# A change to a kernel

A Trainium2 kernel in raw Bass. Each change is traced through the code before it is run; then its result is given, and at the end why.

## The inputs

From the reference program:

~~~python
kernel_name = 'mk_xattn_ffn_d4_seqx_r8_4d8c52'
~~~

The reference program's inputs, by name, type and shape:

~~~text
x: float32 [2, 256, 128]
ctx_1024: float32 [2, 512, 128]
fside_BxS2_0: float32 [2, 512]
L0_xattn_w_out: float32 [128, 128]
L0_xattn_b_out: float32 [128]
L0_ffn_Wg: float32 [128, 8]
L0_ffn_alpha: float32 [8]
L0_ffn_ln_w: float32 [8, 128]
L0_ffn_ln_b: float32 [8, 128]
L0_ffn_fc1_w: float32 [8, 128, 512]
L0_ffn_fc1_b: float32 [8, 512]
L0_ffn_fc2_w: float32 [8, 512, 128]
L0_ffn_fc2_b: float32 [8, 128]
L1_xattn_Wq: float32 [128, 128]
L1_xattn_bq: float32 [128]
L1_xattn_Wk: float32 [128, 128]
L1_xattn_bk: float32 [128]
L1_xattn_Wv: float32 [128, 128]
L1_xattn_bv: float32 [128]
L1_xattn_Wo: float32 [128, 128]
L1_xattn_bo: float32 [128]
L1_ffn_index_b: int32 [256]
L1_ffn_index_t: int32 [256]
L1_ffn_sw1: float32 [64, 128]
L1_ffn_sb1: float32 [64]
L1_ffn_sw2: float32 [64, 128]
L1_ffn_sb2: float32 [64]
L1_ffn_sw3: float32 [128, 64]
L1_ffn_sb3: float32 [128]
L1_ffn_s_ln_g: float32 [64]
L1_ffn_s_ln_b: float32 [64]
L1_ffn_sg_w: float32 [1, 128]
L1_ffn_sg_b: float32 [1]
L1_ffn_eg_w: float32 [8, 128]
L1_ffn_eg_b: float32 [8]
L1_ffn_exp_bias: float32 [8]
L1_ffn_ew1: float32 [8, 64, 128]
L1_ffn_eb1: float32 [8, 64]
L1_ffn_ew2: float32 [8, 64, 128]
L1_ffn_eb2: float32 [8, 64]
L1_ffn_ew3: float32 [8, 128, 64]
L1_ffn_eb3: float32 [8, 128]
L1_ffn_sel_ln_g: float32 [64]
L1_ffn_sel_ln_b: float32 [64]
L2_xattn_Wq: float32 [128, 128]
L2_xattn_Wk: float32 [128, 128]
L2_xattn_Wv: float32 [128, 128]
L2_ffn_clip_x: float32 [1]
L2_ffn_clip_down: float32 [1]
L2_ffn_w_gate: float32 [352, 128]
L2_ffn_w_up: float32 [352, 128]
L2_ffn_w_down: float32 [128, 352]
L3_xattn_Wq: float32 [128, 16, 64]
L3_xattn_bq: float32 [16, 64]
L3_xattn_Wk: float32 [128, 16, 64]
L3_xattn_bk: float32 [16, 64]
L3_xattn_Wv: float32 [128, 16, 64]
L3_xattn_bv: float32 [16, 64]
L3_xattn_Wo: float32 [16, 64, 128]
L3_xattn_bo: float32 [128]
L3_ffn_ln1_w: float32 [128]
L3_ffn_ln2_w: float32 [128]
L3_ffn_wqkv: float32 [192, 128]
L3_ffn_wo: float32 [128, 128]
L3_ffn_gate_w: float32 [8, 128]
L3_ffn_w13: float32 [8, 512, 128]
L3_ffn_w2: float32 [8, 128, 256]
~~~

## The kernel

This version passes the check below. Parts that the changes do not touch are left out, as marked.

~~~python
from contextlib import ExitStack
import numpy as np
import concourse.bass as bass
from concourse import mybir
F32 = mybir.dt.float32
BF16 = mybir.dt.bfloat16
I32 = mybir.dt.int32
U32 = mybir.dt.uint32
ALU = mybir.AluOpType
ACT = mybir.ActivationFunctionType
AX_X = mybir.AxisListType.X
ABSMAX = bass.bass_isa.ReduceOp.absmax
P = 128
NT = 4
T = NT * P
B = 2
SQ = T // B
SK = 512
NK = B * SK
KT = NK // P
H = 16
HD = 8
# ... lines 23 to 28 stand in the diff
F0 = 512
H1 = 64
NU = E + 1
# ... lines 32 to 36 left out
EPS = 1e-5
ROUND = 1.5 * 2.0 ** 23
# ... lines 39 to 47 stand in the diff
W_C = dict(w12=NU * P, w3=5 * P)
W_D = dict(wg1=NU, wq2=P, wk2=P, wv2=P, wqkv=192, wo3f=P,
           gate3=E, wo3=8 * P)
def columns(widths):
    at, out = 0, {}
# ... lines 53 to 56 left out
def mega_kernel(nc, d, out_dram):
    ctx = ExitStack()
    with ctx:
        def sb(name, shape, dt=F32):
            return ctx.enter_context(nc.sbuf_tensor(name, shape, dt))
# ... lines 62 to 67 left out
        const_t, C = pack("const_t", CONST)
        cols_t, CB = pack("cols_t", COLS)
        rows_t, RB = pack("rows_t", ROWS)
        wa_t, WA = pack("wa_t", W_A)
        wb_t, WB = pack("wb_t", W_B)
        wd_t, WD = pack("wd_t", W_D)
        Kst = sb("Kst", [P, H, NK], BF16)
        Qst = sb("Qst", [P, H, T], BF16)
        REP = sb("REP", [P, 4 * H * PAD], BF16)
        REPv = REP[:, :].rearrange("p (t h r) -> p t h r", t=4, h=H)
        VX = sb("VX", [P, 8192])
        Vaug = VX[:, 0:4096].rearrange("p (k h w) -> p k h w", k=KT, h=H)
        w12 = VX[:, 4096:4096 + NU * P]
# ... lines 81 to 86 stand in the diff
        fc2 = FC[:, 4096:8192].rearrange("p (e c n) -> p e c n", e=E, c=4)
        Q3 = FC[:, 0:4096].rearrange("p (r t) -> p r t", r=8)
# ... lines 89 to 114 left out
        K4 = FC[:, 6144:7168].bitcast(BF16).rearrange("p (h t) -> p h t", h=KV3)
# ... lines 116 to 124 left out
        xn = sb("xn", [P, NT, P])
        scr = sb("scr", [P, 4 * T])
        lnT = scr[:, 0:T]
        zT = scr[:, T:2 * T]
        Onat = scr[:, 2 * T:3 * T].rearrange("p (t n) -> p t n", t=NT)
# ... lines 130 to 136 stand in the diff
        identb = sb("identb", [P, P], BF16)
        maskb = sb("maskb", [P, 2, P], BF16)
        onesel = sb("onesel", [P, 4, P], BF16)
# ... lines 140 to 148 left out
        warmth = sb("warmth", [P, 2])
# ... lines 150 to 164 left out
        ps = ctx.enter_context(nc.psum_tensor("ps", [P, 8, 512], F32))
        def bank(b, n=1):
# ... lines 167 to 180 stand in the diff
            kv2_ready kv2_read q2_ready q2_read s2_ready nm2_ready p2_ready p2_turned pt2_ready
# ... lines 182 to 186 left out
            stored""".split()
        S = {n: sem(n) for n in names}
# ... lines 189 to 197 stand in the diff
        lots_till = []
        for n, (_, _, heads) in enumerate(tiles):
# ... lines 200 to 237 stand in the diff
            i.then_inc(done, 1)
        def spread_and_stack(eng, to_spread, to_stack):
            odd, done = (1, s.stack_act) if eng is nc.scalar else (0, s.stack_dve)
            def stack_lots(tile):
                for n, (tl, h0, nh) in enumerate(lots):
                    if tl == tile and n % 2 == odd:
                        eng.wait_ge(s.rep_turned, n + 1)
                        stack_copy(eng, n, tl, h0, nh).then_inc(done, 1)
            behind = list(to_stack)
            for n in to_spread:
                spread(eng, n)
                while behind and behind[0] <= n - 2:
# ... lines 250 to 255 stand in the diff
        LAG = 2
# ... lines 257 to 261 left out
        def pair3(n):
            g, c, qt = n // 4, n // 2 % 2, n % 2
            b, h0 = group_heads(2, g)
# ... lines 265 to 267 left out
        def add_expert(dve, e, count, b0, y_base=0):
# ... lines 269 to 272 left out
            for t in range(NT):
                i = dve.scalar_tensor_tensor(out=x[:, t, :], in0=y[:, t, :], scalar=comb[:, t, e:e + 1],
                                             in1=x[:, t, :], op0=ALU.mult, op1=ALU.add)
# ... lines 276 to 290 stand in the diff
            sp.dma_start(w12, d["w12"]).then_inc(s.ld_w12, 16)
            sp.dma_start(w3s, d["w3s"]).then_inc(s.ld_w3s, 16)
            sp.dma_start(b12, d["b12"]).then_inc(s.ld_b12, 16)
# ... lines 294 to 302 stand in the diff
            sp.dma_start(w2e, d["w2e"]).then_inc(s.ld_w2e, 16)
            sp.wait_ge(s.y_added, 2 * E)
            sp.dma_start(out_dram, x[:, :, :]).then_inc(s.stored, 16)
            sp.wait_ge(s.stored, 16)
        @block.gpsimd
        def _(pool):
            chain = [0]
            def link(ins):
# ... lines 311 to 341 stand in the diff
                link(pool.tensor_tensor(V3[:, k, :], V3[:, k, :], RB["bv3"], ALU.add))
                pool.tensor_scalar(V3[:, k, :], V3[:, k, :], CB["maskk"][:, k:k + 1], None, ALU.mult)\
# ... lines 344 to 368 left out
            rstd_of(9)
# ... lines 370 to 376 stand in the diff
        def _(act):
            def ln_out(k):
                act.wait_ge(s.xn_turned, TURNS.index(k) + 1)
                dst = zT if k == 2 else lnT
                if k in (9, 10):
                    w = CB["rms1"] if k == 9 else CB["rms2"]
                    act.activation(dst[:, :], bank(0), ACT.Copy, scale=w).then_inc(s.lnT_ready, 1)
                else:
                    act.copy(dst[:, :], bank(0)).then_inc(s.lnT_ready, 1)
            def attention(a):
                scale = SCALES[a]
                for step in range(G + 5):
                    g = step - 2
                    n_units = (UNIT[a + 1] - UNIT[a]) // G
                    for part in range(2):
                        if 0 <= g < G:
                            for u in range(part * n_units // 2, (part + 1) * n_units // 2):
                                n = UNIT[a] + g * n_units + u
                                act.wait_ge(s.st_ready, n + 1)
# ... lines 396 to 401 left out
                        if part == 0 and 0 <= step - 1 < G:
                            m = groups(a, step - 1)
# ... lines 404 to 411 stand in the diff
                        act.wait_ge(s.pv_ready, m + 1)
# ... lines 413 to 418 left out
            def queries3(r):
                act.wait_ge(s.q3_ready, r + 1)
                act.activation(Q3[:, r, :], bank(O_BANKS[r % 2]), ACT.Identity,
                               bias=bq3s[:, r:r + 1], scale=float(DH3) ** -0.5).then_inc(s.q3_out, 1)
            def attention3():
                for n in range(PAIRS3 + LAG):
                    m = n - LAG
                    for half in range(2):
# ... lines 427 to 436 left out
                        if n < PAIRS3:
# ... lines 438 to 441 left out
                            act.activation(P3[:, i % 8, :], bank(S_BANKS[n % 2][half]), ACT.Exp,
                                           bias=nm3[:, i % 8:i % 8 + 1],
# ... lines 444 to 446 left out
            def onat_out(n):
# ... lines 448 to 455 stand in the diff
            onat_out(0)
            act.wait_ge(s.ld_cols, 16)
# ... lines 458 to 461 left out
            for e in range(E):
                for c in range(4):
                    n = 4 * e + c
                    act.wait_ge(s.h_ready, n + 1)
                    if e >= 2:
# ... lines 467 to 479 stand in the diff
            ln_out(4)
            act.wait_ge(s.logit_ready, 2)
# ... lines 482 to 488 left out
            def values3(n0, n1):
                for n in range(n0, n1):
                    k, half = n // 2, n % 2
                    act.wait_ge(s.v3_ready, n + 1)
                    act.copy(V3[:, k, half * 512:(half + 1) * 512], bank(v3_bank(n))).then_inc(s.v3_act, 1)
# ... lines 494 to 501 left out
            act.activation(rstd[:, 0:NT * NU], ve[:, 0:NT * NU], ACT.Sqrt).then_inc(s.std1_ready, 1)
            values3(9, 12)
            for n in range(4):
# ... lines 505 to 507 left out
                act.copy(to, bank(6 + n % 2)).then_inc(s.kv2_read, 1)
# ... lines 509 to 541 left out
            act.copy(xqT[:, :], bankb(0)[:, 0:T]).then_inc(s.xqT_ready, 1)
# ... lines 543 to 554 left out
            queries3(1)
# ... lines 556 to 562 stand in the diff
            for e in range(E):
                for c in range(2):
                    act.wait_ge(s.h_ready, 4 * E + 4 * e + c + 1)
                    if 2 * e + c >= 2:
                        act.wait_ge(s.hd_ready, E + 2 * e + c - 1)
# ... lines 568 to 572 left out
        def _(dve):
            chain = [0]
            def link(ins):
                chain[0] += 1
                ins.then_inc(s.dve_done, 1)
                dve.wait_ge(s.dve_done, chain[0])
            told = {}
            def signal(ins, name):
                told[name] = told.get(name, 0) + 1
# ... lines 582 to 587 stand in the diff
                link(i)
                for t in range(NT):
                    i = dve.bn_aggr(mv[:, t, :], st6[:, t, :])
# ... lines 591 to 599 stand in the diff
                i.then_inc(s.xn_ready, 1)
            def rms_normalise(k):
                for t in range(NT):
                    i = dve.tensor_tensor_reduce(out=rest[:, t * P:(t + 1) * P], in0=x[:, t, :],
                                                 in1=x[:, t, :], scale=1.0 / P, scalar=0.0, op0=ALU.mult,
                                                 op1=ALU.add, accum_out=mv[:, t, 1:2])
                i.then_inc(s.var_ready, 1)
                dve.wait_ge(s.rstd_ready, k + 1)
# ... lines 608 to 619 stand in the diff
                signal(dve.tensor_copy(parts[:, 1, at:at + n], r), 'parts_ready')
                link(dve.tensor_tensor(r, r, parts[:, 1, at:at + n], ALU.subtract))
                signal(dve.tensor_copy(parts[:, 2, at:at + n], r), 'parts_ready')
# ... lines 623 to 723 left out
            def mix(j0, j1):
                for j, w in ((0, j0), (1, j1)):
                    i = dve.tensor_tensor(oh[:, j, :, :], oh[:, j, :, :],
# ... lines 727 to 751 stand in the diff
            project(0)
            normalise(1)
            dve.wait_ge(s.xn_ready, 2)
            normalise(2)
            dve.wait_ge(s.ld_cols, 16)
            dve.wait_ge(s.logit_ready, 1)
# ... lines 758 to 785 left out
            def hidden_input(e):
                if e >= 2:
# ... lines 788 to 830 stand in the diff
                i = dve.tensor_reduce(qs[:, 32 + 3 * m:35 + 3 * m],
# ... lines 832 to 840 left out
            dve.wait_ge(s.logit_ready, 2)
# ... lines 842 to 910 left out
                dve.tensor_scalar(ZT[:, r, :], bank(r), CB["gcol"][:, r:r + 1], None, ALU.mult)\
# ... lines 912 to 975 left out
            signal(dve.tensor_scalar(bq3s[:, :], CB["bq3"], float(DH3) ** -0.5, None, ALU.mult), 'bq3_ready')
# ... lines 977 to 985 left out
            dve.wait_ge(s.xn_ready, 9)
# ... lines 987 to 991 left out
            for pair in range(2):
# ... lines 993 to 1008 left out
                link(dve.tensor_tensor(q2, q2, qrot[:, 2 * pair:2 * pair + 2, :], ALU.add))
# ... lines 1010 to 1017 stand in the diff
            dve.wait_ge(s.xn_ready, 11)
            link(dve.tensor_tensor(x_f, x_f, zT, ALU.add))
            def route():
                dve.wait_ge(s.logit_ready, 3)
# ... lines 1022 to 1037 left out
            for e in range(E):
                for c in range(2):
# ... lines 1040 to 1043 left out
                    dve.tensor_tensor(actT[:, e % 2, c, :], SG[:, c, :], bank(2 + c), ALU.mult)\
                        .then_inc(s.hd_ready, 1)
# ... lines 1046 to 1051 left out
        def _(pe):
            ident = C["ident"]
            def turn_xn(k):
                pe.wait_ge(s.xn_ready, k + 1)
                for t in range(NT):
                    i = pe.transpose(bank(0)[:, t * P:(t + 1) * P], xn[:, t, :], ident)
                i.then_inc(s.xn_turned, 1)
            def stack(tile_range):
                for n, (tl, h0, nh) in enumerate(lots):
                    if tl not in tile_range:
                        continue
# ... lines 1063 to 1076 stand in the diff
                    if n >= 2:
# ... lines 1078 to 1084 stand in the diff
                            o = bank(n % 2)[:, c * P:(c + 1) * P]
                            pe.matmul(o, Qst[0:PAD, h0 + c, b * SQ:b * SQ + P], K4[0:PAD, h0 // 4, b * SQ:b * SQ + P],
# ... lines 1087 to 1096 left out
            def scores_exp(a, g, part):
                b, h0 = group_heads(a, g)
                n_units = (UNIT[a + 1] - UNIT[a]) // G
                pe.wait_ge(s.mrow_ready, groups(a, g) + 1)
                for u in range(part * n_units // 4, (part + 1) * n_units // 4):
# ... lines 1102 to 1105 left out
                    if a < 2:
                        h = h0 + u
# ... lines 1108 to 1114 stand in the diff
                            ok = o[:, c * SQ:(c + 2) * SQ].rearrange("p (c q) -> p c q", c=2)
                            pe.matmul(ok, K4[0:PAD, h0 // 4, b * SQ:b * SQ + P],
                                      Qst[0:PAD, h0 + c:h0 + c + 2, b * SQ:(b + 1) * SQ], start=True, stop=False)
# ... lines 1118 to 1123 left out
                    else:
                        ok = o[:, 0:512].rearrange("p (c q) -> p c q", c=4)
# ... lines 1126 to 1132 left out
                    i.then_inc(s.st_ready, 1)
            def turn_max(a, g):
# ... lines 1135 to 1139 left out
                if n and (back >= 0 or g == 0):
                    pe.wait_ge(s.o_ready, a * G + back + 1 if g else a * G)
# ... lines 1142 to 1249 left out
            def project(n, a, w):
                pe.wait_ge(s.o_ready, (a + 1) * G)
# ... lines 1252 to 1258 left out
            def project3():
                for t in range(NT):
                    pe.wait_ge(s.o3_ready, G // 2 if t < 2 else G)
# ... lines 1262 to 1266 left out
            def values3(n0, n1):
                for n in range(n0, n1):
                    if n >= 3:
                        pe.wait_ge(s.v3_act, n - 2 if n < 14 else n - 1)
# ... lines 1271 to 1280 stand in the diff
            turn_xn(1)
# ... lines 1282 to 1285 left out
            i.then_inc(s.logit_ready, 1)
            turn_xn(2)
            pe.wait_ge(s.ld_cols, 16)
            pe.wait_ge(s.ld_fc1, 16)
            pe.wait_ge(s.ld_fc2, 16)
            pe.wait_ge(s.lnT_ready, 2)
            def expert_up(e):
                pe.wait_ge(s.hd_ready, e + 1)
# ... lines 1294 to 1298 left out
            def expert_down(e):
# ... lines 1300 to 1305 left out
                                      fc2[:, e, c, :], start=(c == 0), stop=(c == 3))
# ... lines 1307 to 1320 stand in the diff
                    pe.wait_ge(s.comb_ready, 1)
                    for t in range(NT):
                        i = pe.transpose(bank(7)[0:E, t * P:(t + 1) * P], comb[:, t, 0:E], ident)
# ... lines 1324 to 1348 stand in the diff
            pe.wait_ge(s.lnT_ready, 4)
# ... lines 1350 to 1355 left out
            i.then_inc(s.logit_ready, 1)
# ... lines 1357 to 1364 left out
            pe.wait_ge(s.comb_ready, 2)
            for t in range(NT):
                i = pe.transpose(bank(6)[0:NU, t * P:(t + 1) * P], comb[:, t, :], ident)
            i.then_inc(s.comb_turned, 1)
# ... lines 1369 to 1375 left out
            pe.wait_ge(s.combT_ready, 2)
# ... lines 1377 to 1486 left out
            for pair in range(2):
                for j in range(2):
                    t = 2 * pair + j
# ... lines 1490 to 1497 stand in the diff
            pe.wait_ge(s.lnT_ready, 8)
            pe.wait_ge(s.ld_w13, 16)
            pe.wait_ge(s.ld_w2e, 16)
            def up3(e):
                for c in range(4):
                    if e:
                        if c < 2:
                            pe.wait_ge(s.act_ready, 4 * E + 2 * (e - 1) + c + 1)
                        else:
                            pe.wait_ge(s.hd_ready, E + 2 * (e - 1) + c - 1)
                    pe.matmul(bank(c), w13[:, e, c * P:(c + 1) * P], lnT[:, :], start=True, stop=True)\
                        .then_inc(s.h_ready, 1)
            def down3(e):
                pe.wait_ge(s.hd_ready, E + 2 * e + 2)
# ... lines 1512 to 1522 left out
            i.then_inc(s.logit_ready, 1)
# ... lines 1524 to 1527 left out
def kernel(**inputs):
# ... lines 1529 to 1537 left out
    def row(v):
        return np.broadcast_to(v.reshape(1, -1), (P, v.size))
# ... lines 1540 to 1546 left out
    const = pack(CONST, dict(
        ident=np.eye(P, dtype=f32), mask_n=np.where(i[None, :] > i[:, None], f32(NEG), f32(0)),
        mask_t=np.where(i[:, None] > i[None, :], f32(NEG), f32(0)), cos=np.cos(angle), sin=np.sin(angle) * sign,
        tokpos=np.stack([i, i + P], 1).astype(f32), eidx=row(np.arange(E, dtype=f32))))
    sel = np.zeros((4 * NPART, H, NK), bfloat16)
    onesel = np.zeros((P, 4, P), bfloat16)
# ... lines 1553 to 1556 left out
    gcol = np.stack([np.concatenate([g, g])] * 4 + [np.concatenate([a["L1_ffn_s_ln_g"], np.ones(H1, f32)])], 1)
    bsel = np.zeros((P, 5, NU), f32)
    for u in range(NU):
        bsel[H1 * (u % 2):H1 * (u % 2 + 1), u // 2, u] = lb if u < E else a["L1_ffn_s_ln_b"]
# ... lines 1561 to 1571 stand in the diff
    b1 = np.concatenate([a["L1_ffn_eb1"], a["L1_ffn_sb1"][None]], 0)
# ... lines 1573 to 1612 left out
~~~

## The check

Each version is built for the chip and then run in the instruction-level simulator with its race detector on. The run must end, and the outputs must be finite and agree with the reference within bounds. A version can fail by a data race, a semaphore race, a deadlock, NaN or inf, wrong values, a read of memory that it has not written, or a refusal by the build. The simulator fills memory that was never written with NaN and refuses most reads of bytes that still belong to an earlier tile.

## Change 1, to the kernel above

~~~diff
--- before.py
+++ after.py
@@ -23,6 +23,9 @@
 NPART = 3
 PAD = 96
 MROW = PAD + 4 * NPART
+PROWS = NPART * HD
+MAXR = 4 * NPART
+ROWS_A = MAXR + NPART * PROWS
 VW = 32
 G = 8
 E = 8
@@ -39,9 +42,9 @@
 QMAX = 127.0
 NEG = -1e30
 CONST = dict(ident=P, mask_n=P, mask_t=P, cos=NT * HD, sin=NT * HD, tokpos=2, eidx=E)
-COLS = dict(ln0_w=E, ln0_b=E, fc1_b=E * 4, gcol=5, bq3=8, bk3=8, rms1=1, rms2=1, maskk=KT,
+COLS = dict(ln0_w=E, ln0_b=E, fc1_b=E * 4, gcol=5, bq3=8, bk3=8, rms1=1, rms2=1, bq1=1, bk1=1, maskk=KT,
             bsel=5 * NU, fc2_b=P, b9=P)
-ROWS = dict(bo0=P, alpha=E, bq1=P, bk1=P, bv1=P, bo1=P, gb=NU, ebias=E, bo3=P,
+ROWS = dict(bo0=P, alpha=E, bv1=P, bo1=P, gb=NU, ebias=E, bo3=P,
             clip=2, bv3=1024)
 W_A = dict(wo0=P, wg0=E)
 W_B = dict(wq1=P, wk1=P, wv1=P, wo1=P)
@@ -81,6 +84,8 @@
         b12 = VX[:, 5888:5888 + NU * P]
         w3s = VX[:, 5248:5248 + 5 * P].rearrange("p (u n) -> p u n", u=5)
         K3 = VX[:, :].rearrange("p (r k) -> p r k", r=8)
+        Kparts = REP[:, 0:NPART * NK].rearrange("p (i k) -> p i k", i=NPART)
+        Qparts = REP[:, NPART * NK:NPART * (NK + T)].rearrange("p (i t) -> p i t", i=NPART)
         V3 = Kst[:, :, :].rearrange("p h k -> p (h k)").bitcast(F32).rearrange("p (k n) -> p k n", k=KT)
         FC = sb("FC", [P, 8192])
         fc1 = FC[:, 0:4096].rearrange("p (e f) -> p e f", e=E)
@@ -130,7 +135,9 @@
         OT = scr[:, 3 * T:4 * T]
         P3 = Qst[:, :, :].rearrange("p h t -> p (h t)").bitcast(F32).rearrange("p (s k) -> p s k", s=8)
         OT3b = [OT3, scr[:, :].rearrange("p (r q) -> p r q", r=8)]
-        parts = sb("parts", [P, NPART, SK + SQ], BF16)
+        parts = sb("parts", [P, NPART, 640], BF16)
+        Kscr = nc.dram_tensor("k_rows", (PROWS, H, NK), BF16).ap()
+        Qscr = nc.dram_tensor("q_rows", (PROWS + 2 * HD, H, T), BF16).ap()
         rest = sb("rest", [P, T])
         ctxT = sb("ctxT", [P, NK])
         CTXN = PR[:, 0:1024].rearrange("p (k n) -> p k n", k=KT)
@@ -167,14 +174,16 @@
             return ps[:, b:b + n, :].rearrange("p b n -> p (b n)")
         def bankb(b):
             return ps[:, b, :].bitcast(BF16)
-        names = """ld_const ld_x ld_ctxT ld_ctx ld_cols ld_rows ld_sel ld_wa ld_wb ld_fc1 ld_fc2
+        names = """ld_const ld_x ld_ctxT ld_ctx ld_cols ld_rows ld_sel ld_onesel ld_wa ld_wb ld_fc1 ld_fc2
             ld_w12 ld_w3s ld_b12 ld_w2 ld_wd ld_w3 ld_idx ld_w13 ld_w2e
             dve_done pool_done setup_dve setup_pool
+            masks_ready k_split q_split k0_stored0 k0_stored1 q0_stored0 q0_stored1 k1_stored0 k1_stored1 q1_stored0 q1_stored1
+            k0_loaded0 k0_loaded1 q0_loaded0 q0_loaded1 k1_loaded0 k1_loaded1 q1_loaded0 q1_loaded1 rows_zero
             parts_ready rep_dve rep_act rep_pool rep_turned stack_dve stack_act
             var_ready rstd_ready xn_ready xn_turned lnT_ready
             smax_ready smax_read m_ready m_turned mrow_ready st_ready p_ready pv_ready ot_ready
             ot_turned o_ready onat_turned onatT_ready proj_ready x_ready
-            kv1_ready kv1_read logit_ready comb_ready comb_turned combT_ready hd_ready
+            k1_ready k1_read v1_ready v1_read logit_ready comb_ready comb_turned combT_ready hd_ready
             h_ready act_ready y_ready y_added gate_exp gate_diff
             u_ready hh_ready silu_ready c_ready sq_ready var1_ready std1_ready z_ready z_turned zT_dve zT_act
             b9_ready b9_read
@@ -189,9 +198,6 @@
         s = type("Sems", (), S)
         block = ctx.enter_context(nc.Block())
         tiles = []
-        for b in range(B):
-            tiles += [("k", t, H) for t in range(4 * b, 4 * b + 4)] + [("q", t, H) for t in range(2 * b, 2 * b + 2)]
-        tiles += [("k", t, H) for t in range(KT)] + [("Q", t, H) for t in range(NT)]
         for t in range(NT):
             tiles += [("4", t, KV3), ("r", t, H)]
         lots = []
@@ -200,38 +206,33 @@
             for h in range(0, heads, 8):
                 lots.append((n, h, min(8, heads)))
             lots_till.append(len(lots))
-        PARTS_TILL = [n for n in range(4) for _ in range(2 if n % 2 else 4)] + [*range(4, 12)] + [12] * 4 \
-            + [13] * 4 + [14] * 4
-        OLD_TILES = [0, 0, 4, 6] + [10] * 4 + [13, 14, 15, 16] + [20, 24, 24]
-        PHASE_TILES = [range(0, 12), range(12, 24), range(24, 32)]
+        ROPE_TILES = range(0, 8)
         def stacked(eng, till_tile):
             n = lots_till[till_tile]
             eng.wait_ge(s.stack_dve, (n + 1) // 2)
             eng.wait_ge(s.stack_act, n // 2)
         MAXB = [0, 64, 128, 128 + 24]
         UNIT = [0, 32, 64, 64 + 16]
-        TURNS = [1, 2, 3, 4, 5, 7, 9, 10]
-        K1 = range(12, 20)
-        K1_LOTS = range(24, 40)
+        TURNS = [0, 1, 2, 3, 4, 5, 7, 9, 10]
         def lot_bank(n):
-            return 6 + n % 2 if n in K1_LOTS else 3 + n % 4
+            return 3 + n % 4
         def groups(a, g):
             return a * G + g
         def stack_copy(eng, n, tl, h0, nh):
             kind, t, _ = tiles[tl]
-            dst = {"k": Kst, "q": Qst, "Q": Qst, "r": Qst, "4": K4}[kind]
+            dst = {"r": Qst, "4": K4}[kind]
             src = bankb(lot_bank(n))[0:PAD, 0:nh * P].rearrange("p (h t) -> p h t", h=nh)
             to = dst[0:PAD, h0:h0 + nh, t * P:(t + 1) * P]
             return eng.tensor_copy(to, src) if eng is nc.vector else eng.copy(to, src)
         def spread(eng, n):
             kind, t, heads = tiles[n]
             j, done = {nc.gpsimd: (0, s.rep_pool), nc.scalar: (1, s.rep_act), nc.vector: (2, s.rep_dve)}[eng]
-            at = {"k": P * (t % 4), "q": SK + P * (t % 2), "Q": P * t, "4": 160 * t + P, "r": 160 * t}[kind]
-            eng.wait_ge(s.parts_ready, NPART * PARTS_TILL[n] + j + 1)
+            at = {"4": 160 * t + P, "r": 160 * t}[kind]
+            eng.wait_ge(s.parts_ready, NPART * (n // 4) + j + 1)
             if n >= 4:
                 eng.wait_ge(s.rep_turned, lots_till[n - 4])
             v = REPv[:, n % 4, 0:heads, 0:72].rearrange("p h (i j c) -> p h i j c", i=3, j=3)
-            to = v[:, :, j, :, :] if kind in "qQr" else v[:, :, :, j, :]
+            to = v[:, :, j, :, :] if kind == "r" else v[:, :, :, j, :]
             src = parts[:, j, at:at + heads * HD].rearrange("p (h o c) -> p h o c", h=heads, o=1)\
                 .to_broadcast([P, heads, 3, HD])
             i = eng.copy(to, src) if eng is nc.scalar else eng.tensor_copy(to, src)
@@ -250,6 +251,7 @@
                     stack_lots(behind.pop(0))
             for tile in behind:
                 stack_lots(tile)
+        MROW0 = [0, 0, PAD]
         SCALES = [float(P) ** -0.5, float(HD) ** -0.5, float(HD) ** -0.5]
         PAIRS3 = H // 2 * 2 * B
         S_BANKS, T_BANKS, O_BANKS = ((0, 1), (2, 3)), (4, 5), (6, 7)
@@ -276,15 +278,45 @@
             i.then_inc(s.y_added, 1)
         @block.sync
         def _(sp):
+            def store_keys(phase, b):
+                for i in range(NPART):
+                    sp.wait_ge(s.k_split, NPART * (2 * phase + b) + i + 1)
+                    sp.dma_start(Kscr[HD * i:HD * (i + 1), :, b * SK:(b + 1) * SK].rearrange("c h k -> h c k"),
+                                 Kparts[:, i, b * SK:(b + 1) * SK]).then_inc(S[f"k{phase}_stored{b}"], 16)
+            def load_keys(phase, b):
+                sp.wait_ge(S[f"k{phase}_stored{b}"], 16 * NPART)
+                for a in range(NPART):
+                    sp.dma_start(Kst[MAXR + PROWS * a:MAXR + PROWS * (a + 1), :, b * SK:(b + 1) * SK],
+                                 Kscr[:, :, b * SK:(b + 1) * SK]).then_inc(S[f"k{phase}_loaded{b}"], 16)
+            def store_queries(phase, b):
+                for i in range(NPART):
+                    sp.wait_ge(s.q_split, NPART * (2 * phase + b) + i + 1)
+                    for at in ((i, i + NPART) if i < 2 else (i,)):
+                        sp.dma_start(Qscr[HD * at:HD * (at + 1), :, b * SQ:(b + 1) * SQ].rearrange("c h k -> h c k"),
+                                     Qparts[:, i, b * SQ:(b + 1) * SQ]).then_inc(S[f"q{phase}_stored{b}"], 16)
+            def load_queries(phase, b):
+                sp.wait_ge(S[f"q{phase}_stored{b}"], 16 * (NPART + 2))
+                for a in range(NPART):
+                    sp.dma_start(Qst[MAXR + PROWS * a:MAXR + PROWS * (a + 1), :, b * SQ:(b + 1) * SQ],
+                                 Qscr[HD * a:HD * a + PROWS, :, b * SQ:(b + 1) * SQ])\
+                        .then_inc(S[f"q{phase}_loaded{b}"], 16)
+            sp.dma_start(x[:, :, :], d["x"]).then_inc(s.ld_x, 16)
+            sp.dma_start(ctxT[:, :], d["ctxT"]).then_inc(s.ld_ctxT, 16)
             sp.dma_start(const_t[:, :], d["const"]).then_inc(s.ld_const, 16)
-            sp.dma_start(x[:, :, :], d["x"]).then_inc(s.ld_x, 16)
+            sp.dma_start(Kst[0:MAXR, :, :], d["sel"]).then_inc(s.ld_sel, 16)
             sp.dma_start(CTXN, d["ctx"]).then_inc(s.ld_ctx, 16)
+            store_keys(0, 0)
+            store_keys(0, 1)
+            load_keys(0, 0)
+            store_queries(0, 0)
+            load_queries(0, 0)
+            load_keys(0, 1)
+            store_queries(0, 1)
+            load_queries(0, 1)
             sp.dma_start(rows_t[:, :], d["rows"]).then_inc(s.ld_rows, 16)
-            sp.dma_start(Kst[PAD:MROW, :, :], d["sel"]).then_inc(s.ld_sel, 16)
-            sp.dma_start(onesel[:, :, :], d["onesel"]).then_inc(s.ld_sel, 16)
+            sp.dma_start(onesel[:, :, :], d["onesel"]).then_inc(s.ld_onesel, 16)
             sp.dma_start(wa_t[:, :], d["w_a"]).then_inc(s.ld_wa, 16)
             sp.dma_start(cols_t[:, :], d["cols"]).then_inc(s.ld_cols, 16)
-            sp.dma_start(ctxT[:, :], d["ctxT"]).then_inc(s.ld_ctxT, 16)
             sp.dma_start(wb_t[:, :], d["w_b"]).then_inc(s.ld_wb, 16)
             sp.dma_start(fc1, d["fc1"]).then_inc(s.ld_fc1, 16)
             sp.dma_start(fc2, d["fc2"]).then_inc(s.ld_fc2, 16)
@@ -294,9 +326,15 @@
             sp.dma_start(wd_t[:, :], d["w_d"]).then_inc(s.ld_wd, 16)
             sp.wait_ge(s.pv_ready, G)
             sp.dma_start(idx, d["idx"]).then_inc(s.ld_idx, 16)
+            for b in range(B):
+                store_keys(1, b)
+            for b in range(B):
+                load_keys(1, b)
             sp.wait_ge(s.y_ready, E + 1)
             sp.dma_start(w2_t, d["w_2"]).then_inc(s.ld_w2, 16)
-            sp.wait_ge(s.rep_turned, lots_till[PHASE_TILES[1][-1]])
+            for b in range(B):
+                store_queries(1, b)
+                load_queries(1, b)
             sp.dma_start(W3, d["w3"]).then_inc(s.ld_w3, 16)
             sp.wait_ge(s.pv3_ready, G)
             sp.dma_start(w13, d["w13"]).then_inc(s.ld_w13, 16)
@@ -311,31 +349,33 @@
                 chain[0] += 1
                 ins.then_inc(s.pool_done, 1)
                 pool.wait_ge(s.pool_done, chain[0])
+            def clear_max_rows():
+                pool.memset(Qst[0:MAXR, :, :].rearrange("p h t -> p (h t)").bitcast(F32), 0.0)\
+                    .then_inc(s.rows_zero, 1)
             pool.memset(nhalf[:, :], -0.5).then_inc(s.setup_pool, 1)
-            pool.memset(VX[:, 0:4096], 0.0).then_inc(s.setup_pool, 1)
-            pool.wait_ge(s.setup_pool, 2)
-            pool.memset(Vaug[:, :, :, HD:HD + 1], 1.0).then_inc(s.setup_pool, 1)
+            clear_max_rows()
+            pool.wait_ge(s.setup_pool, 1)
             def rstd_of(k):
                 pool.wait_ge(s.var_ready, k + 1)
                 link(pool.tensor_scalar(ve[:, 0:NT], mv[:, :, 1], EPS, None, ALU.add))
                 pool.tensor_tensor(rstd[:, 0:NT], ve[:, 0:NT], nhalf[:, 0:NT], ALU.pow)\
                     .then_inc(s.rstd_ready, 1)
-            pool.wait_ge(s.setup_dve, 1)
-            spread(pool, 0)
-            spread(pool, 1)
             rstd_of(0)
-            for n in range(2, 12):
-                spread(pool, n)
+            pool.wait_ge(s.ld_const, 16)
+            pool.tensor_copy(identb[:, :], C["ident"]).then_inc(s.masks_ready, 1)
+            pool.memset(VX[:, 0:4096], 0.0).then_inc(s.setup_pool, 1)
+            pool.wait_ge(s.setup_pool, 2)
+            pool.memset(Vaug[:, :, :, HD:HD + 1], 1.0).then_inc(s.setup_pool, 1)
+            pool.tensor_copy(maskb[:, 0, :], C["mask_n"]).then_inc(s.masks_ready, 1)
+            pool.tensor_copy(maskb[:, 1, :], C["mask_t"]).then_inc(s.masks_ready, 1)
             pool.wait_ge(s.ld_ctx, 16)
             pool.tensor_copy(Vaug[:, :, :, 0:HD], CTXN.rearrange("p k (h c) -> p k h c", h=H))\
                 .then_inc(s.setup_pool, 1)
             rstd_of(1)
             rstd_of(2)
-            for n in K1:
-                spread(pool, n)
+            pool.wait_ge(s.st_ready, UNIT[1])
+            clear_max_rows()
             rstd_of(3)
-            for n in PHASE_TILES[1][8:12]:
-                spread(pool, n)
             rstd_of(4)
             def bias_values(k):
                 pool.wait_ge(s.v3_act, 2 * k + 2)
@@ -370,7 +410,7 @@
             pool.wait_ge(s.proj_ready, 3)
             pool.memset(REP[:, :].bitcast(F32), 0.0).then_inc(s.setup_pool, 1)
             pool.wait_ge(s.setup_pool, 5)
-            for n in PHASE_TILES[2]:
+            for n in ROPE_TILES:
                 spread(pool, n)
             rstd_of(10)
         @block.scalar
@@ -404,8 +444,8 @@
                             gg = step - 1
                             act.wait_ge(s.m_turned, m + 1)
                             b, h0 = group_heads(a, gg)
-                            act.copy(Qst[PAD:MROW, h0:h0 + 4, b * SQ:(b + 1) * SQ],
-                                     bankb(2)[0:12, 0:SQ].unsqueeze(1).to_broadcast([12, 4, SQ]))\
+                            act.copy(Qst[MROW0[a]:MROW0[a] + MAXR, h0:h0 + 4, b * SQ:(b + 1) * SQ],
+                                     bankb(2)[0:MAXR, 0:SQ].unsqueeze(1).to_broadcast([MAXR, 4, SQ]))\
                                .then_inc(s.mrow_ready, 1)
                     if 0 <= step - 3 < G:
                         m = groups(a, step - 3)
@@ -448,8 +488,6 @@
                 act.wait_ge(s.onat_turned, n + 1)
                 act.copy(OT[:, :], bank(0)).then_inc(s.onatT_ready, 1)
             act.wait_ge(s.setup_dve, 1)
-            for b in range(B):
-                spread_and_stack(act, range(6 * b, 6 * b + 6), range(6 * b, 6 * b + 6))
             warm(ACT.Exp)
             act.wait_ge(s.setup_pool, 4)
             attention(0)
@@ -467,13 +505,7 @@
                         act.wait_ge(s.y_ready, e - 1)
                     act.activation(actT[:, e % 2, c, :], bank(c), ACT.Gelu_apprx_tanh,
                                    bias=CB["fc1_b"][:, n:n + 1]).then_inc(s.act_ready, 1)
-                if e >= 1:
-                    spread_and_stack(act, [K1[e - 1]], [])
-                if e >= 2:
-                    spread_and_stack(act, [], [K1[e - 2]])
-            spread_and_stack(act, [K1[E - 1]], K1[E - 2:E])
             ln_out(3)
-            spread_and_stack(act, PHASE_TILES[1][8:12], PHASE_TILES[1][8:12])
             warm(ACT.Exp)
             attention(1)
             onat_out(1)
@@ -556,7 +588,7 @@
             attention3()
             ln_out(9)
             act.wait_ge(s.setup_pool, 5)
-            spread_and_stack(act, PHASE_TILES[2], PHASE_TILES[2])
+            spread_and_stack(act, ROPE_TILES, ROPE_TILES)
             attention(2)
             onat_out(2)
             ln_out(10)
@@ -582,6 +614,9 @@
                 ins.then_inc(S[name], 1)
                 dve.wait_ge(S[name], told[name])
             def normalise(k, to=xn, keep=None):
+                variances(k, keep)
+                normalised(k, to)
+            def variances(k, keep=None):
                 src = xn if k == 2 else x
                 for t in range(NT):
                     i = dve.bn_stats(st6[:, t, :], src[:, t, :])
@@ -591,9 +626,11 @@
                 i.then_inc(s.var_ready, 1)
                 if keep is not None:
                     link(dve.tensor_copy(keep, x[:, :, :].rearrange("p t n -> p (t n)")))
+            def normalised(k, to=xn):
+                src = xn if k == 2 else x
                 dve.wait_ge(s.rstd_ready, k + 1)
                 if k == 2:
-                    dve.wait_ge(s.xn_turned, 1)
+                    dve.wait_ge(s.xn_turned, 2)
                 for t in range(NT):
                     i = dve.tensor_scalar(to[:, t, :], src[:, t, :], mv[:, t, 0:1], rstd[:, t:t + 1],
                                           ALU.subtract, ALU.mult)
@@ -608,12 +645,20 @@
                 for t in range(NT):
                     i = dve.tensor_scalar(xn[:, t, :], x[:, t, :], rstd[:, t:t + 1], None, ALU.mult)
                 i.then_inc(s.xn_ready, 1)
-            splits = [0]
+            def split_rows(to, src, r, bias, done):
+                def less(part):
+                    if bias is None:
+                        return dve.tensor_tensor(r, src, part, ALU.subtract)
+                    return dve.scalar_tensor_tensor(out=r, in0=src, scalar=bias, in1=part, op0=ALU.add,
+                                                    op1=ALU.subtract)
+                first = dve.tensor_copy(to[:, 0, :], src) if bias is None else \
+                    dve.tensor_scalar(to[:, 0, :], src, bias, None, ALU.add)
+                signal(first, done)
+                link(less(to[:, 0, :]))
+                signal(dve.tensor_copy(to[:, 1, :], r), done)
+                link(dve.tensor_tensor(r, r, to[:, 1, :], ALU.subtract))
+                signal(dve.tensor_copy(to[:, 2, :], r), done)
             def split(src, at, n):
-                if OLD_TILES[splits[0]]:
-                    dve.wait_ge(s.rep_pool, OLD_TILES[splits[0]])
-                    dve.wait_ge(s.rep_act, OLD_TILES[splits[0]])
-                splits[0] += 1
                 r = rest[:, 0:n]
                 signal(dve.tensor_copy(parts[:, 0, at:at + n], src), 'parts_ready')
                 link(dve.tensor_tensor(r, src, parts[:, 0, at:at + n], ALU.subtract))
@@ -727,25 +772,18 @@
                                           gt[:, :, w:w + 1].to_broadcast([P, NT, E]), ALU.mult)
                 link(i)
                 link(dve.tensor_tensor(comb[:, :, 0:E], oh[:, 0, :, :], oh[:, 1, :, :], ALU.add))
-            dve.memset(warmth[:, :], 0.0)
-            dve.memset(REP[:, :].bitcast(F32), 0.0).then_inc(s.setup_dve, 1)
-            dve.wait_ge(s.setup_dve, 1)
-            dve.wait_ge(s.ld_const, 16)
-            dve.tensor_copy(identb[:, :], C["ident"]).then_inc(s.setup_dve, 1)
-            dve.tensor_copy(maskb[:, 0, :], C["mask_n"]).then_inc(s.setup_dve, 1)
-            dve.tensor_copy(maskb[:, 1, :], C["mask_t"]).then_inc(s.setup_dve, 1)
+            dve.memset(warmth[:, :], 0.0).then_inc(s.setup_dve, 1)
             xn_f = xn[:, :, :].rearrange("p t n -> p (t n)")
+            dve.wait_ge(s.ld_x, 16)
+            variances(0)
+            dve.wait_ge(s.ld_ctxT, 16)
+            split_rows(Kparts[:, :, 0:SK], ctxT[:, 0:SK], rest[:, 0:SK], None, 'k_split')
+            normalised(0)
+            split_rows(Kparts[:, :, SK:NK], ctxT[:, SK:NK], rest[:, 0:SK], None, 'k_split')
+            dve.wait_ge(s.xn_turned, 1)
             for b in range(B):
-                dve.wait_ge(s.ld_ctx, 16)
-                split(CTXN[:, 4 * b:4 * b + 4, :].rearrange("p k n -> p (k n)"), 0, SK)
-                spread_and_stack(dve, range(6 * b, 6 * b + 2), range(0))
-                if b == 0:
-                    dve.wait_ge(s.ld_x, 16)
-                    normalise(0)
-                    dve.wait_ge(s.xn_ready, 1)
-                spread_and_stack(dve, range(6 * b + 2, 6 * b + 4), range(6 * b, 6 * b + 2))
-                split(xn_f[:, b * SQ:(b + 1) * SQ], SK, SQ)
-                spread_and_stack(dve, range(6 * b + 4, 6 * b + 6), range(6 * b + 2, 6 * b + 6))
+                split_rows(Qparts[:, :, b * SQ:(b + 1) * SQ], bank(0)[:, b * SQ:(b + 1) * SQ], rest[:, 0:SQ], None,
+                           'q_split')
             dve.wait_ge(s.ld_rows, 16)
             add_row("bo0")
             attention(0)
@@ -788,43 +826,42 @@
                     dve.wait_ge(s.h_ready, 4 * (e - 1))
                 dve.tensor_scalar(hdT[:, e % 2, :], zT[:, :], CB["ln0_w"][:, e:e + 1],
                                   CB["ln0_b"][:, e:e + 1], ALU.mult, ALU.add).then_inc(s.hd_ready, 1)
-            def keys_values(t):
-                dve.wait_ge(s.kv1_ready, t + 1)
-                kv = bank(6)
-                dve.tensor_tensor(Vaug[:, t, :, 0:HD], kv[:, P:2 * P].rearrange("p (h c) -> p h c", h=H),
-                                  RB["bv1"].rearrange("p (h c) -> p h c", h=H), ALU.add)
-                signal(dve.tensor_tensor(Onat[:, t % 4, :], kv[:, 0:P], RB["bk1"], ALU.add), 'kv1_read')
-                split(Onat[:, t % 4, :], P * (t % 4), P)
-                spread_and_stack(dve, [K1[t]], [])
+            def keys1(b):
+                dve.wait_ge(s.k1_ready, b + 1)
+                dve.wait_ge(S[f"k0_stored{b}"], 16 * NPART)
+                split_rows(Kparts[:, :, b * SK:(b + 1) * SK], bank(6), rest[:, 0:SK], CB["bk1"], 'k_split')
+            def values1(b):
+                dve.wait_ge(s.v1_ready, b + 1)
+                dve.tensor_tensor(Vaug[:, 4 * b:4 * b + 4, :, 0:HD],
+                                  bank(6).rearrange("p (k h c) -> p k h c", k=4, h=H),
+                                  RB["bv1"].rearrange("p (h c) -> p h c", h=H).unsqueeze(1).to_broadcast([P, 4, H, HD]),
+                                  ALU.add).then_inc(s.v1_read, 1)
             hidden_input(0)
             for e in range(E):
                 if e == 2:
                     dve.wait_ge(s.comb_turned, 1)
                     dve.tensor_copy(combT[0:E, :], bank(7)[0:E, :]).then_inc(s.combT_ready, 1)
-                if e >= 1:
-                    keys_values(e - 1)
                 if e + 1 < E:
                     hidden_input(e + 1)
                 if e >= 1:
                     add_expert(dve, e - 1, e - 1, 4)
-                if e >= 2:
-                    spread_and_stack(dve, [], [K1[e - 2]])
-                if e == 4:
+                if e in (2, 3):
+                    keys1(e - 2)
+                if e in (4, 5):
+                    values1(e - 4)
+                if e == 6:
                     indexed_tokens()
-            keys_values(E - 1)
             add_expert(dve, E - 1, E - 1, 4)
-            spread_and_stack(dve, [], [K1[E - 2]])
             dve.wait_ge(s.y_ready, E + 1)
             dve.wait_ge(s.y_added, E)
             signal(dve.tensor_tensor(x[:, :, :], x[:, :, :], bank(3).rearrange("p (t n) -> p t n", t=NT),
                                    ALU.add), 'x_ready')
             normalise(3)
-            spread_and_stack(dve, [], [K1[E - 1]])
             dve.wait_ge(s.q2_ready, 1)
-            link(dve.tensor_tensor(Onat[:, :, :], bank(2).rearrange("p (t n) -> p t n", t=NT),
-                                   RB["bq1"].unsqueeze(1).to_broadcast([P, NT, P]), ALU.add))
-            split(Onat.rearrange("p t n -> p (t n)"), 0, T)
-            spread_and_stack(dve, PHASE_TILES[1][8:12], PHASE_TILES[1][8:12])
+            for b in range(B):
+                dve.wait_ge(S[f"q0_stored{b}"], 16 * (NPART + 2))
+                split_rows(Qparts[:, :, b * SQ:(b + 1) * SQ], bank(2)[:, b * SQ:(b + 1) * SQ], rest[:, 0:SQ],
+                           CB["bq1"], 'q_split')
             add_row("bo1")
             dve.wait_ge(s.ld_w2, 16)
             for m, name in enumerate(("gate2", "up2")):
@@ -1010,8 +1047,8 @@
                 split(q2.rearrange("p t n -> p (t n)"), 320 * pair, 320)
                 if pair == 0:
                     dve.wait_ge(s.setup_pool, 5)
-                    spread_and_stack(dve, PHASE_TILES[2][0:4], [])
-            spread_and_stack(dve, PHASE_TILES[2][4:8], PHASE_TILES[2])
+                    spread_and_stack(dve, ROPE_TILES[0:4], [])
+            spread_and_stack(dve, ROPE_TILES[4:8], ROPE_TILES)
             attention(2)
             project(3, last=False)
             rms_normalise(10)
@@ -1063,14 +1100,16 @@
                     for spread_by in (s.rep_dve, s.rep_act, s.rep_pool):
                         pe.wait_ge(spread_by, tl + 1)
                     if n >= 4:
-                        back = 2 if n in K1_LOTS else 4
-                        pe.wait_ge(s.stack_act if n % 2 else s.stack_dve, (n - back) // 2 + 1)
+                        pe.wait_ge(s.stack_act if n % 2 else s.stack_dve, (n - 4) // 2 + 1)
                     for h in range(nh):
                         i = pe.transpose(bankb(lot_bank(n))[0:PAD, h * P:(h + 1) * P],
                                          REPv[:, tl % 4, h0 + h, :], identb[:, :])
                     i.then_inc(s.rep_turned, 1)
             def scores_max(a, g, part):
                 b, h0 = group_heads(a, g)
+                if a < 2 and g in (0, G // 2) and part == 0:
+                    pe.wait_ge(S[f"k{a}_loaded{b}"], 16 * NPART)
+                    pe.wait_ge(S[f"q{a}_loaded{b}"], 16 * NPART)
                 n_banks = (MAXB[a + 1] - MAXB[a]) // G
                 for u in range(part * n_banks // 4, (part + 1) * n_banks // 4):
                     n = MAXB[a] + g * n_banks + u
@@ -1078,7 +1117,7 @@
                         pe.wait_ge(s.smax_read, n - 1)
                     if a < 2:
                         q0, h = b * SQ + (u // 4) * P, h0 + u % 4
-                        i = pe.matmul(bank(n % 2), Qst[0:PAD, h, q0:q0 + P], Kst[0:PAD, h, b * SK:(b + 1) * SK],
+                        i = pe.matmul(bank(n % 2), Qst[0:ROWS_A, h, q0:q0 + P], Kst[0:ROWS_A, h, b * SK:(b + 1) * SK],
                                       start=True, stop=True)
                     elif u == 0:
                         for c in range(4):
@@ -1108,7 +1147,7 @@
                         for k in range(4):
                             k0 = b * SK + k * P
                             ok = o[:, k * SQ:(k + 1) * SQ]
-                            i = pe.matmul(ok, Kst[0:MROW, h, k0:k0 + P], Qst[0:MROW, h, b * SQ:(b + 1) * SQ],
+                            i = pe.matmul(ok, Kst[0:ROWS_A, h, k0:k0 + P], Qst[0:ROWS_A, h, b * SQ:(b + 1) * SQ],
                                           start=True, stop=True)
                     elif u == 0:
                         for c in range(0, 4, 2):
@@ -1271,10 +1310,12 @@
                     pe.matmul(bank(v3_bank(n)), ctxT[:, (n // 2) * P:(n // 2 + 1) * P],
                               W3[:, 2, (n % 2) * 512:(n % 2 + 1) * 512], start=True, stop=True)\
                         .then_inc(s.v3_ready, 1)
-            pe.wait_ge(s.setup_dve, 4)
-            stack(PHASE_TILES[0])
-            stacked(pe, PHASE_TILES[0][-1])
-            pe.wait_ge(s.ld_sel, 32)
+            pe.wait_ge(s.ld_const, 16)
+            turn_xn(0)
+            pe.wait_ge(s.q_split, B * NPART)
+            pe.wait_ge(s.ld_sel, 16)
+            pe.wait_ge(s.rows_zero, 1)
+            pe.wait_ge(s.masks_ready, 1)
             attention(0)
             pe.wait_ge(s.ld_wa, 16)
             project(0, 0, WA["wo0"])
@@ -1307,14 +1348,20 @@
                 i.then_inc(s.y_ready, 1)
             pe.wait_ge(s.ld_wb, 16)
             pe.wait_ge(s.ld_ctxT, 16)
-            def keys_values(t):
-                if t >= 2:
-                    pe.wait_ge(s.stack_dve, lots_till[K1[t - 2]] // 2)
-                if t:
-                    pe.wait_ge(s.kv1_read, t)
-                pe.matmul(bank(6)[:, 0:P], ctxT[:, t * P:(t + 1) * P], WB["wk1"], start=True, stop=True)
-                pe.matmul(bank(6)[:, P:2 * P], ctxT[:, t * P:(t + 1) * P], WB["wv1"],
-                          start=True, stop=True).then_inc(s.kv1_ready, 1)
+            def keys1(b):
+                if b:
+                    pe.wait_ge(s.k_split, NPART * (B + 1))
+                pe.matmul(bank(6), WB["wk1"], ctxT[:, b * SK:(b + 1) * SK], start=True, stop=True)\
+                    .then_inc(s.k1_ready, 1)
+            def values1(b):
+                if b:
+                    pe.wait_ge(s.v1_read, b)
+                else:
+                    pe.wait_ge(s.k_split, NPART * 2 * B)
+                for k in range(4):
+                    i = pe.matmul(bank(6)[:, k * P:(k + 1) * P], ctxT[:, (4 * b + k) * P:(4 * b + k + 1) * P],
+                                  WB["wv1"], start=True, stop=True)
+                i.then_inc(s.v1_ready, 1)
             expert_up(0)
             for e in range(E):
                 if e == 1:
@@ -1324,25 +1371,22 @@
                     i.then_inc(s.comb_turned, 1)
                 if e + 1 < E:
                     expert_up(e + 1)
-                keys_values(e)
                 expert_down(e)
-                if e:
-                    pe.wait_ge(s.combT_ready, 1)
-                    pe.wait_ge(s.kv1_read, e + 1)
-                    stack(K1[e - 1:e])
+                if e in (1, 2):
+                    keys1(e - 1)
+                if e in (3, 4):
+                    values1(e - 3)
+            pe.wait_ge(s.combT_ready, 1)
             for t in range(NT):
                 i = pe.matmul(bank(3)[:, t * P:(t + 1) * P], combT[0:E, t * P:(t + 1) * P],
                               CB["fc2_b"][0:E, :], start=True, stop=True)
             i.then_inc(s.y_ready, 1)
-            stack(K1[E - 1:E])
             turn_xn(3)
             pe.wait_ge(s.lnT_ready, 3)
-            for t in range(NT):
-                i = pe.matmul(bank(2)[:, t * P:(t + 1) * P], lnT[:, t * P:(t + 1) * P], WB["wq1"],
-                              start=True, stop=True)
-            i.then_inc(s.q2_ready, 1)
-            stack(PHASE_TILES[1][8:12])
-            stacked(pe, PHASE_TILES[1][-1])
+            pe.matmul(bank(2), WB["wq1"], lnT[:, :], start=True, stop=True).then_inc(s.q2_ready, 1)
+            pe.wait_ge(s.q_split, 2 * B * NPART)
+            pe.wait_ge(s.rows_zero, 2)
+            pe.wait_ge(s.v1_read, B)
             attention(1)
             project(1, 1, WB["wo1"])
             turn_xn(4)
@@ -1490,8 +1534,10 @@
                     i = pe.matmul(bank(1 + pair)[:, 192 * j:192 * (j + 1)], lnT[:, t * P:(t + 1) * P],
                                   WD["wqkv"], start=True, stop=True)
                 i.then_inc(s.qkv_ready, 1)
-            stack(PHASE_TILES[2])
-            stacked(pe, PHASE_TILES[2][-1])
+            stack(ROPE_TILES)
+            stacked(pe, ROPE_TILES[-1])
+            pe.wait_ge(s.masks_ready, 3)
+            pe.wait_ge(s.ld_onesel, 16)
             attention(2)
             project(3, 2, WD["wo3f"])
             turn_xn(10)
@@ -1561,11 +1607,10 @@
     cols = pack(COLS, dict(
         ln0_w=a["L0_ffn_ln_w"].T, ln0_b=a["L0_ffn_ln_b"].T, fc1_b=chunks(a["L0_ffn_fc1_b"]), gcol=gcol,
         bq3=a["L3_xattn_bq"].reshape(8, P).T, bk3=a["L3_xattn_bk"].reshape(8, P).T,
-        rms1=a["L3_ffn_ln1_w"], rms2=a["L3_ffn_ln2_w"], maskk=a["fside_BxS2_0"].reshape(KT, P).T, bsel=bsel,
+        rms1=a["L3_ffn_ln1_w"], rms2=a["L3_ffn_ln2_w"], bq1=a["L1_xattn_bq"], bk1=a["L1_xattn_bk"], maskk=a["fside_BxS2_0"].reshape(KT, P).T, bsel=bsel,
         fc2_b=on_top(a["L0_ffn_fc2_b"]), b9=on_top(np.concatenate([a["L1_ffn_eb3"], a["L1_ffn_sb3"][None]], 0))))
     rows = pack(ROWS, dict(
-        bo0=row(a["L0_xattn_b_out"]), alpha=row(a["L0_ffn_alpha"]), bq1=row(a["L1_xattn_bq"]),
-        bk1=row(a["L1_xattn_bk"]), bv1=row(a["L1_xattn_bv"]), bo1=row(a["L1_xattn_bo"]),
+        bo0=row(a["L0_xattn_b_out"]), alpha=row(a["L0_ffn_alpha"]), bv1=row(a["L1_xattn_bv"]), bo1=row(a["L1_xattn_bo"]),
         gb=row(np.concatenate([a["L1_ffn_eg_b"], a["L1_ffn_sg_b"]])), ebias=row(a["L1_ffn_exp_bias"]),
         bo3=row(a["L3_xattn_bo"]), clip=row(np.concatenate([a["L2_ffn_clip_x"], a["L2_ffn_clip_down"]])),
         bv3=row(a["L3_xattn_bv"])))
~~~

### Trace

1. Hunks in order.
- Constants: `PROWS`=24, `MAXR`=12, `ROWS_A`=84; `bq1`, `bk1` move from ROWS to COLS.
- `Kparts`, `Qparts` alias `REP`; `parts` shrinks to 640; DRAM `Kscr`, `Qscr` are new.
- Semaphores: `k_split`, `q_split`, stored/loaded per phase and b, `rows_zero`, `masks_ready`, `ld_onesel`, `k1_*`, `v1_*`.
- Tiles keep only rope; `TURNS` gains 0; `MROW0` is new.
- SP: stores and loads through DRAM. Pool: masks, `clear_max_rows`. ACT: max rows at `MROW0[a]`, spreads dropped.
- DVE: `variances`/`normalised`, `split_rows`, `keys1`, `values1`. PE: `turn_xn(0)`, 84-row matmuls, bank 6 keys and values.
- Host: biases follow.

2. Sizes. `REP` has 4*16*96 = 6144 bf16 columns. Kparts takes 0:3072, Qparts 3072:4608. `rest` has 512 columns, enough for SK. `parts` has at most 320+320 = 640; the last spread ends at 160*3+128+32 = 640. SBUF use falls.

3. Are the products right? K block a holds parts 0,1,2 at rows 12+24a. Qscr rows of 8 hold parts 0,1,2,0,1, 40 rows in all. Block a reads `Qscr[8a:8a+24]`: (0,1,2), (1,2,0), (2,0,1). With K's (0,1,2) all nine pairs occur once. Partition order of `ctxT` is h*8+c, and `"c h k -> h c k"` walks h, then c, the same order. The source is [128,512] and the destination [16,8,512]: equal counts in equal order, last dim contiguous, and the SBUF side steps partitions only in dim 0. Whether the builder insists on equal shapes is not printed; no printed line refuses it.

4. Are rows 0:84 all written? Kst 0:12 comes from `sel`, now loaded at 0 with shape (12,H,NK); PE waits `ld_sel` 16. Rows 12:84 come from three loads of 24; PE waits 48 at g=0 and g=4. Qst 0:12 is zeroed by Pool (`rows_zero` 1), 12:84 by loads. Start partition 0 with 84 rows is a legal contraction. For a=2 `MROW0` is 96, as before, with `onesel` waited separately.

5. Can zero rows be spoiled before the max matmul? ACT writes heads h0..h0+3 of one b only after `m_turned` for that group, which follows its max. Before attention 1, Pool waits `st_ready` 32, the last score of attention 0; those matmuls followed `mrow_ready`. PE waits `rows_zero` 2. Closed.

6. Start-up on DVE. `variances(0)` raises `var_ready` 1; Pool answers in `rstd_of(0)` after `setup_pool` 1, needing no DMA. Splits: `signal` and `link` wait each step, so `rest` and `to` are read only after completion. DVE signals k_split 3, then 6, with normalised(0) between. `turn_xn(0)` writes bank 0 after `xn_ready` 1; DVE waits `xn_turned` 1, reads bank 0, reaches q_split 6; PE waits 6 before attention reuses bank 0. The SP queue sits on k_split 6 and q_split 6; x, ctxT and const were issued first, so no cycle. `ld_rows` comes after, and DVE needs it only after the q splits.

7. Turn counts. turn 0 makes 1, turn 1 makes 2. `ln_out(1)` expects index 1, +1 = 2. normalised(2) waits 2 before overwriting `xn`. ln_out(3) expects 4. normalise(1) overwrites `xn` after the earlier wait of 1. Any fixed `xn_turned` number in left-out lines cannot be checked.

8. DMA semaphores. Each carries 3 or 5 transfers and is waited only at 48 or 80, the full total; the Trainium skill's DMA page warns that when several in-flight transfers share a semaphore, early increments of one can fill the count of another. There is one semaphore per phase and b, so a partial sum cannot meet a wait.

9. Reuse of buffers in phase 1. `keys1(b)` waits `k0_stored{b}`; queries wait `q0_stored{b}` 80. Kscr and Kst are overwritten by SP after `pv_ready` G=8; PE had waited both `k0_loaded` before reaching it, so the phase-0 DRAM reads are finished. The same chain covers Qscr and Qst. Kst loads of phase 1 wait `k1_stored`.

10. Expert loop by hand. PE e=1: keys1(0), `k1_ready` 1. DVE e=2: splits, k_split 9. PE e=2 after down(2): waits 9, keys1(1). DVE e=3: k_split 12. PE e=3: waits 12, values1(0). DVE e=4 reads, `v1_read` 1. PE e=4: waits 1, values1(1). DVE e=5: `v1_read` 2, and PE waits 2 before attention 1. up(3) needs hd_ready 4, given at DVE e=2 before keys1(0) is needed; up(4) needs 5, given at e=3 before keys1(1). No cycle. Bank 6 is always guarded. SP waits k_split 9 and 12 after the weights and idx are issued.

11. Query phase 1. PE writes bank 2 as [feature, token], `bq1` is a [P,1] column, `ld_cols` waited earlier. PE waits q_split 12 before attention 1 reuses bank 2.

12. Does the W3 DMA lose its guard? The old wait was `rep_turned` for phase 1. W3 is indexed as 3 by 1024 fp32, 12 KiB, the size of REP; its definition is left out. If it lies on REP, its bytes are Kparts and Qparts. `load_keys(1,b)` and `load_queries(1,b)` make SP wait every stored semaphore before W3 is issued, and DVE's part reads precede its last split signal. Closed either way. Pool zeroes REP before the rope spreads.

13. Rope. 12 lots; the first waits are `rep_*` tl+1 with counters from 0. parts_ready: n//4 is 0 for tiles 0..3 and 1 for 4..7, two splits. Banks 3..6 with n from 0 match 48%4=0. `masks_ready` 3 and `ld_onesel` are waited.

14. `values1` operands: Vaug with k,h,c free dims, one PSUM input, RB broadcast over k. Three free dims fit a three-dimensional pattern. Pool touches no PSUM in the new lines.

15. The riskiest new access is the DRAM round trip with its REP reuse, closed by full-count waits on stored and loaded plus `pv_ready` 8. What remains is build acceptance of the DMA's unlike shapes and unseen fixed counts. The forecast is a pass.

Verdict before the run: it passes the check (chance of passing: 77 in 100).

### Result

The version passed the check. It also gave the right result on a Trainium2 chip.

## Why change 1 passed

A near version failed with a semaphore race:

~~~text
SemaphoreRace: SP (I-102) increments semaphore 106:ld_sel from 16 to 32 and is not ordered after PE (I-3141)'s wait for it >= 16, which can be met by SP (I-55) (incremented it to 16) and also by this update: on hardware the wait may pass after either.
~~~

From that version to this one:

~~~diff
--- before.py
+++ after.py
@@ -175,5 +175,5 @@
         def bankb(b):
             return ps[:, b, :].bitcast(BF16)
-        names = """ld_const ld_x ld_ctxT ld_ctx ld_cols ld_rows ld_sel ld_wa ld_wb ld_fc1 ld_fc2
+        names = """ld_const ld_x ld_ctxT ld_ctx ld_cols ld_rows ld_sel ld_onesel ld_wa ld_wb ld_fc1 ld_fc2
             ld_w12 ld_w3s ld_b12 ld_w2 ld_wd ld_w3 ld_idx ld_w13 ld_w2e
             dve_done pool_done setup_dve setup_pool
@@ -315,5 +315,5 @@
             load_queries(0, 1)
             sp.dma_start(rows_t[:, :], d["rows"]).then_inc(s.ld_rows, 16)
-            sp.dma_start(onesel[:, :, :], d["onesel"]).then_inc(s.ld_sel, 16)
+            sp.dma_start(onesel[:, :, :], d["onesel"]).then_inc(s.ld_onesel, 16)
             sp.dma_start(wa_t[:, :], d["w_a"]).then_inc(s.ld_wa, 16)
             sp.dma_start(cols_t[:, :], d["cols"]).then_inc(s.ld_cols, 16)
@@ -1538,5 +1538,5 @@
             stacked(pe, ROPE_TILES[-1])
             pe.wait_ge(s.masks_ready, 3)
-            pe.wait_ge(s.ld_sel, 32)
+            pe.wait_ge(s.ld_onesel, 16)
             attention(2)
             project(3, 2, WD["wo3f"])
~~~

The change splits one PE wait, the one for 32 before `attention(0)`, into two. Attention 0 now reads `Kst[0:ROWS_A, ...]`, whose rows 0 to 11 come from `d["sel"]`, while `onesel` is needed only before `attention(2)`. PE therefore waits only `pe.wait_ge(s.ld_sel, 16)` before `attention(0)`.

In the near version the `onesel` DMA also incremented `ld_sel`, from 16 to 32. SP issues it after `load_queries(0, 1)`. That chain depends on PE's `turn_xn(0)` through DVE's query splits, but not on PE's later `ld_sel` wait. So nothing keeps the second increment behind the wait, or behind the first increment, which the wait counts. The message says this: I-102 raises 106:ld_sel and is not ordered after I-3141's wait for 16, which I-55 can also meet.

The Trainium skill's DMA page gives the hardware side. Engines finish independently, so early increments of one transfer can fill the count of another in flight on the same semaphore.

Here the `onesel` transfer ends in `.then_inc(s.ld_onesel, 16)`, and PE has `pe.wait_ge(s.ld_onesel, 16)` before `attention(2)`. Each semaphore has one transfer and one full count. In the kernel before the change both transfers used `ld_sel`, protected by the only printed wait, for the total: `pe.wait_ge(s.ld_sel, 32)`.

The new stored and loaded semaphores in these hunks are waited only at their totals, 48 or 80.

The trace in hindsight. Steps 4, 8 and 13 bear most on the outcome. Step 4 notes `ld_sel` 16 and that `onesel` is "waited separately", and step 13 notes `ld_onesel`. Step 8 states the full-count rule but applies it only to the stored and loaded semaphores, so the point that broke the near version, a wait for 16 on a semaphore that reaches 32, was never posed as a question.

Recounted: stores carry 3 key or 5 query transfers, 48 or 80; the loads carry 3, 48; `Kparts` and `Qparts` end at 4608 of 6144 columns.

The run settles step 3's doubt about unlike DMA shapes and step 7's about unseen `xn_turned` counts. Step 12 rested on the left-out definition of `W3`, and its argument covered both cases.

To carry over. When a change lowers the count of a wait, list every DMA that increments that semaphore and check that each one beyond the count is ordered after the wait or after the increments that the wait counts, or has a semaphore of its own.
